# A change to a kernel

A Trainium2 kernel in Tile. Each change is traced through the code before it is run; then its result is given, and at the end why.

## The inputs

From the reference program:

~~~python
kernel_name = 'mk_recurrent_d1_jaxref_r4_19e06c'
def setup_inputs(seed: int=0):
    np.random.seed(seed)
    _w = jnp.asarray
    def _L0_attn_setup():
        import jax, jax.numpy as jnp
        import numpy as np
        EMBED_DIM = 256
        NUM_HEADS = 16
        CONTEXT = 250
        MAX_PERIOD = 10000.0
        HEAD_DIM = EMBED_DIM // NUM_HEADS
        def _apply_rope(q, k):
            B, H, T, D = q.shape
            ds = jnp.arange(D // 2, dtype=jnp.float32)
            freqs = jnp.exp(ds * (-np.log(MAX_PERIOD) * 2.0 / D))
            ts = jnp.arange(T, dtype=jnp.float32)
            ang = ts[:, None] * freqs[None, :]
            cos = jnp.cos(ang)
            sin = jnp.sin(ang)
            def rot(x):
                xr = x.reshape(B, H, T, D // 2, 2)
                xa, xb = (xr[..., 0], xr[..., 1])
                ya = xa * cos - xb * sin
                yb = xa * sin + xb * cos
                return jnp.stack([ya, yb], axis=-1).reshape(B, H, T, D)
            return (rot(q), rot(k))
        key = jax.random.key(seed)
        k1, k2, k3 = jax.random.split(key, 3)
        B, T = (2, 512)
        query = jax.random.normal(k1, (B, T, EMBED_DIM), jnp.float32)
        in_proj_w = jax.random.normal(k2, (3 * EMBED_DIM, EMBED_DIM), jnp.float32) * EMBED_DIM ** (-0.5)
        out_proj_w = jax.random.normal(k3, (EMBED_DIM, EMBED_DIM), jnp.float32) * EMBED_DIM ** (-0.5)
        return {'query': query, 'in_proj_w': in_proj_w, 'out_proj_w': out_proj_w}
    _L0_attn_in = _L0_attn_setup()
    def _L0_ffn_setup():
        import jax, jax.numpy as jnp
        import numpy as np
        import math
        D_IN = 256
        FEATURES = (1024, 1024, 256)
        BATCH, SEQ = (8, 512)
        def _conn_dense(kernel_bool, x):
            w = jnp.where(kernel_bool, jnp.float32(1.0), jnp.float32(-1.0))
            return x @ w
        key = jax.random.key(seed)
        kx, kk0, kk1, kk2 = jax.random.split(key, 4)
        x = jax.random.normal(kx, (BATCH, SEQ, D_IN), dtype=jnp.float32)
        k0 = jax.random.randint(kk0, (2 * D_IN, FEATURES[0]), 0, 2).astype(jnp.bool_)
        k1 = jax.random.randint(kk1, (FEATURES[0], FEATURES[1]), 0, 2).astype(jnp.bool_)
        k2 = jax.random.randint(kk2, (FEATURES[1], FEATURES[2]), 0, 2).astype(jnp.bool_)
        s0 = jnp.asarray(1.0 / math.sqrt(2 * D_IN), dtype=jnp.float32)
        s1 = jnp.asarray(1.0 / math.sqrt(FEATURES[0]), dtype=jnp.float32)
        s2 = jnp.asarray(1.0 / math.sqrt(FEATURES[1]), dtype=jnp.float32)
        return {'x': x, 'k0': k0, 'k1': k1, 'k2': k2, 's0': s0, 's1': s1, 's2': s2}
    _L0_ffn_in = _L0_ffn_setup()
    _d = {'L0_attn_query': _L0_attn_in['query'], 'L0_attn_in_proj_w': _L0_attn_in['in_proj_w'], 'L0_attn_out_proj_w': _L0_attn_in['out_proj_w'], 'L0_ffn_k0': _L0_ffn_in['k0'], 'L0_ffn_k1': _L0_ffn_in['k1'], 'L0_ffn_k2': _L0_ffn_in['k2'], 'L0_ffn_s0': _L0_ffn_in['s0'], 'L0_ffn_s1': _L0_ffn_in['s1'], 'L0_ffn_s2': _L0_ffn_in['s2']}
    _x0 = _d['L0_attn_query']
    _d['L0_attn_query'] = jax.random.normal(jax.random.fold_in(jax.random.key(seed), 1), (8, 512, 256), dtype=_x0.dtype)
    del _x0
    return _d
~~~

## The kernel

This version passes the check below.

~~~python
import heapq
import itertools
from contextlib import ExitStack
import concourse.bass as bass
import concourse.tile as tile
from concourse import mybir
from concourse.bass import ds, ts
from concourse.masks import make_identity
from concourse._compat import with_exitstack
F32 = mybir.dt.float32
F32R = mybir.dt.float32r
U8 = mybir.dt.uint8
AF = mybir.ActivationFunctionType
ALU = mybir.AluOpType
HEADS = 16
CONTEXT = 250
MAX_PERIOD = 10000.0
EPS = 1e-5
MASKED = -1e30
LEAST, MOST = 1e-20, 1e30
@with_exitstack
def tile_attention_times_gated_ffn(
    ctx: ExitStack,
    tc: tile.TileContext,
    x: bass.AP,
    w_qkv: bass.AP,
    w_o: bass.AP,
    k0: bass.AP,
    k1: bass.AP,
    k2: bass.AP,
    s: bass.AP,
    rope: bass.AP,
    out: bass.AP,
):
    nc = tc.nc
    P = 128
    B, T, E = x.shape
    H = HEADS
    D = E // H
    NT = T // P
    EC = E // P
    F0, F1 = k0.shape[1], k1.shape[1]
    NF0, NF1 = F0 // P, F1 // P
    SEEN = (CONTEXT + P) // 2 * 2
    WIN = 3 * P
    NG = H // 4
    assert CONTEXT <= 2 * P and D == 16 and EC == 2 and NT == 4 and NG == 4
    const = ctx.enter_context(tc.tile_pool(name="const", bufs=1))
    xpool = ctx.enter_context(tc.tile_pool(name="xpool", bufs=3))
    one = ctx.enter_context(tc.tile_pool(name="one", bufs=1))
    stacks = ctx.enter_context(tc.tile_pool(name="stacks", bufs=2))
    turned = ctx.enter_context(tc.tile_pool(name="turned", bufs=1))
    work = ctx.enter_context(tc.tile_pool(name="work", bufs=2))
    small = ctx.enter_context(tc.tile_pool(name="small", bufs=4))
    hpool = ctx.enter_context(tc.tile_pool(name="hpool", bufs=1))
    dram = ctx.enter_context(tc.tile_pool(name="dram", bufs=2, space=bass.MemoryType.DRAM))
    PSUM = bass.MemoryType.PSUM
    ps_s = ctx.enter_context(tc.tile_pool(name="ps_s", bufs=2, space=PSUM))
    ps_o = ctx.enter_context(tc.tile_pool(name="ps_o", bufs=1, space=PSUM))
    ps_m = ctx.enter_context(tc.tile_pool(name="ps_m", bufs=3, space=PSUM))
    xs = {}
    def load_x(b, t):
        xs[b, t] = xpool.tile([P, E], F32, tag=f"x{t}", name=f"x_{b}_{t}")
        nc.sync.dma_start(xs[b, t], x[b, ts(t, P), :])
    raw = ctx.enter_context(ExitStack())
    raw_pool = raw.enter_context(tc.tile_pool(name="raw", bufs=1))
    s_sb = const.tile([P, 3], F32, name="s_sb")
    wqkv_sb = const.tile([P, EC, 3 * E], F32, name="wqkv_sb")
    wo_sb = const.tile([P, EC, E], F32, name="wo_sb")
    rope_sb = const.tile([P, 2, T], F32, name="rope_sb")
    kb0 = raw_pool.tile([P, 2 * EC, F0], U8, name="kb0")
    kb1 = raw_pool.tile([P, NF0, F1], U8, name="kb1")
    kb2 = raw_pool.tile([P, NF1, E], U8, name="kb2")
    nc.scalar.dma_start(s_sb, s.partition_broadcast(P))
    nc.scalar.dma_start(kb0, k0.rearrange("(c p) f -> p c f", p=P))
    for t in range(NT):
        load_x(0, t)
    nc.scalar.dma_start(wqkv_sb, w_qkv.rearrange("(c p) f -> p c f", p=P))
    nc.sync.dma_start(rope_sb, rope.rearrange("i p t -> p i t"))
    nc.sync.dma_start(kb1, k1.rearrange("(c p) f -> p c f", p=P))
    nc.sync.dma_start(kb2, k2.rearrange("(c p) f -> p c f", p=P))
    nc.sync.dma_start(wo_sb, w_o.rearrange("(c p) f -> p c f", p=P))
    ident = const.tile([P, P], F32, name="ident")
    make_identity(nc, ident)
    ones = const.tile([P, 1], F32, name="ones")
    nc.gpsimd.memset(ones, 1.0)
    minus_half = const.tile([P, NT], F32, name="minus_half")
    nc.gpsimd.memset(minus_half, -0.5)
    v_pads = []
    for i in range(2):
        vp = const.tile([P, NT, H * (D + 1) + D], F32, name=f"v_pad{i}")
        nc.gpsimd.memset(vp, 1.0)
        v_pads.append(vp)
    counts = const.tile([P, B], F32, name="counts")
    w0_sb = const.tile([P, EC, F0], F32R, name="w0_sb")
    w1_sb = const.tile([P, NF0, F1], F32R, name="w1_sb")
    w2_sb = const.tile([P, NF1, E], F32R, name="w2_sb")
    sgn = const.tile([P, 3], F32, name="sgn")
    sgn2 = const.tile([P, 3], F32, name="sgn2")
    sgnn = const.tile([P, 3], F32, name="sgnn")
    scales = const.tile([P, 2], F32, name="scales")
    def signs():
        nc.vector.tensor_scalar(sgn2, s_sb, 0.0, None, ALU.is_gt)
        nc.vector.tensor_scalar(sgnn, s_sb, 0.0, None, ALU.is_lt)
        nc.vector.tensor_tensor(sgn, sgn2, sgnn, ALU.subtract)
        nc.vector.tensor_scalar(sgn2, sgn, 2.0, None, ALU.mult)
        nc.vector.tensor_scalar(sgnn, sgn, -1.0, None, ALU.mult)
    def make_w0(c):
        nc.vector.tensor_tensor(w0_sb[:, c], kb0[:, c], kb0[:, EC + c], ALU.subtract)
    def make_w1(c, engine):
        if engine is nc.scalar:
            nc.scalar.activation(
                w1_sb[:, c], kb1[:, c], AF.Identity, bias=sgnn[:, 1:2], scale=sgn2[:, 1:2]
            )
        else:
            engine.tensor_scalar(
                w1_sb[:, c], kb1[:, c], sgn2[:, 1:2], sgnn[:, 1:2], ALU.mult, ALU.add
            )
    def make_w2():
        nc.gpsimd.tensor_scalar(w2_sb, kb2, 2.0, -1.0, ALU.mult, ALU.add)
        mag = small.tile([P, 3], F32, tag="mag", name="mag")
        nc.vector.tensor_tensor(mag, s_sb, sgn, ALU.mult)
        nc.vector.tensor_scalar(
            mag[:, 0:1], mag[:, 0:1], 8.0, mag[:, 1:2], ALU.mult, ALU.mult
        )
        nc.vector.tensor_tensor(scales[:, 0:1], mag[:, 0:1], s_sb[:, 2:3], ALU.mult)
        nc.vector.tensor_scalar(scales[:, 1:2], scales[:, 0:1], -1.0, None, ALU.mult)
    SEQ = 42.0
    L1, L2, L3 = 0.87, 3.45, 1.87
    states = {}
    def run(pieces):
        clock, count_, due = 0.0, itertools.count(), []
        def follow(at, more):
            for delay, f in more if isinstance(more, list) else ():
                heapq.heappush(due, (at + delay, next(count_), f))
        for _, cost, f in sorted(pieces, key=lambda piece: piece[0]):
            while due and due[0][0] <= clock:
                at, _, g = heapq.heappop(due)
                follow(at, g())
            more = f()
            clock += cost
            follow(clock, more)
        while due:
            at, _, g = heapq.heappop(due)
            follow(at, g())
    def stats(b):
        st = states[b] = {"v": v_pads[b % 2]}
        mv = small.tile([P, NT, 2], F32, tag="mv", name=f"mv_{b}")
        rstd = small.tile([P, NT], F32, tag="rstd", name=f"rstd_{b}")
        for t in range(NT):
            bn = small.tile([P, 6], F32, tag="bn", name=f"bn_{b}_{t}")
            nc.vector.bn_stats(bn, xs[b, t])
            nc.vector.bn_aggr(mv[:, t, :], bn)
        nc.vector.tensor_scalar(rstd, mv[:, :, 1], EPS, None, ALU.add)
        nc.gpsimd.tensor_tensor(rstd, rstd, minus_half, ALU.pow)
        st["mv"], st["rstd"] = mv, rstd
    def norm(b, t):
        st = states[b]
        xn = st["xn", t] = work.tile([P, E], F32, tag="xn", name=f"xn_{b}_{t}")
        nc.vector.tensor_scalar(
            xn, xs[b, t], st["mv"][:, t, 0:1], st["rstd"][:, t : t + 1],
            ALU.subtract, ALU.mult,
        )
    def turn_x(b, t):
        st = states[b]
        xn = st.pop(("xn", t))
        if t == 0:
            st["xT"] = one.tile([P, EC, T], F32, tag="xT", name=f"xT_{b}")
            for p in "hl":
                st["x" + p] = one.tile([P, EC, T], F32R, tag="x" + p, name=f"x{p}_{b}")
        pt = ps_m.tile([P, EC, P], F32, tag="mm", name=f"xnT_ps_{b}_{t}")
        for c in range(EC):
            nc.tensor.transpose(pt[:, c, :], xn[:, ts(c, P)], ident)
        hi, lo = (st["x" + p][:, :, ts(t, P)] for p in "hl")
        def parts_():
            nc.scalar.mul(hi, pt, sgn[:, 0:1])
            nc.vector.tensor_copy(st["xT"][:, :, ts(t, P)], pt)
        def low():
            nc.vector.scalar_tensor_tensor(
                lo, pt, sgn[:, 0:1], hi.bitcast(F32), ALU.mult, ALU.subtract
            )
        return [(0.0, parts_), (0.5, low)]
    def project_v(b, t):
        st = states[b]
        v = ps_m.tile([P, H, D], F32, tag="mm", name=f"v_ps_{b}_{t}")
        for c in range(EC):
            nc.tensor.matmul(
                v.rearrange("p h d -> p (h d)"),
                st["xT"][:, c, ts(t, P)],
                wqkv_sb[:, c, 2 * E :],
                start=(c == 0),
                stop=(c == EC - 1),
            )
        vs = st["v"][:, t, : H * (D + 1)].rearrange("p (h d) -> p h d", d=D + 1)
        return [(0.0, lambda: nc.scalar.copy(vs[:, :, 0:D], v))]
    def project(b, what, part):
        st = states[b]
        col = E * "qk".index(what) + P * "ab".index(part)
        ps = ps_m.tile([P, T], F32, tag="mm", name=f"{what}{part}_ps_{b}")
        for c in range(EC):
            nc.tensor.matmul(
                ps, wqkv_sb[:, c, ds(col, P)], st["xT"][:, c, :],
                start=(c == 0), stop=(c == EC - 1),
            )
        m = turned.tile(
            [P, 2, T], F32, tag=f"m{part}", name=f"m_{what}{part}_{b}",
            bufs=2 if part == "a" else 1,
        )
        st[what, part] = m
        def times(i):
            nc.vector.tensor_tensor(
                m[:, i], ps, rope_sb[:, i if part == "a" else 1 - i], ALU.mult
            )
        def both():
            times(0)
            times(1)
            if part == "b":
                return [
                    (1.4, lambda: rotate(b, what)),
                    (4.0, lambda: split_hi(b, what)),
                    (5.1, lambda: split_lo(b, what)),
                ]
        return [(0.0, both)]
    def rotate(b, what):
        st = states[b]
        m, n = st[what, "a"], st.pop((what, "b"))
        for i, op in enumerate((ALU.subtract, ALU.add)):
            nc.gpsimd.tensor_tensor(m[:, i], m[:, i], n[:, i], op)
    def to_dram(b, what, part, tile_):
        st = states[b]
        for turn in range(2 if what == "q" else 1):
            if part == 0:
                st["dram", what, turn] = dram.tile(
                    [P, 4, T], F32, tag=f"{what}{turn}", name=f"d{what}{turn}_{b}"
                )
            nc.sync.dma_start(
                st["dram", what, turn][:, ds(2 * (part ^ turn), 2), :], tile_.bitcast(F32)
            )
    def split_hi(b, what):
        st = states[b]
        hi = st["hi"] = turned.tile([P, 2, T], F32R, tag="hi", name=f"{what}h_{b}")
        nc.scalar.copy(hi, st[what, "a"])
        to_dram(b, what, 0, hi)
    def split_lo(b, what):
        st = states[b]
        m = st.pop((what, "a"))
        lo = m.bitcast(F32R)
        nc.vector.tensor_tensor(lo, m, st["hi"].bitcast(F32), ALU.subtract)
        to_dram(b, what, 1, lo)
    def stack(b, g):
        st = states[b]
        for what in ("k0", "q0", "q1"):
            t = stacks.tile([P, T], F32R, tag=what, name=f"{what}_{b}_{g}")
            rows = st["dram", what[0], int(what[1])][32 * g : 32 * g + 32]
            nc.sync.dma_start(t.bitcast(F32), rows.rearrange("p n t -> (p n) t"))
            st[what, g] = t
    def prepare(b):
        if b == 0:
            at = dict(stats=-40, norm=-38, x=-36, k=0, q=3, v=9)
            dx, dp, dv = 1.0, 1.5, 1.5
        else:
            at = dict(stats=9, norm=13.5, x=15, k=21, q=24, v=28)
            dx, dp, dv = 1.3, 1.5, 1.6
            at = {n: SEQ * (b - 1) + f for n, f in at.items()}
        out = [(at["stats"], 0, lambda: stats(b))]
        for t in range(NT):
            out += [
                (at["norm"] + dx * t, 0, lambda t=t: norm(b, t)),
                (at["x"] + dx * t, 0.25, lambda t=t: turn_x(b, t)),
                (at["v"] + dv * t, 0.87, lambda t=t: project_v(b, t)),
            ]
        for what in "kq":
            out += [
                (at[what], 1.75, lambda w=what: project(b, w, "a")),
                (at[what] + dp, 1.75, lambda w=what: project(b, w, "b")),
            ]
        return out
    def layer(b, name, src, w, f, part=0, parts_=1):
        st = states[b]
        nc_in = w.shape[1]
        if f == 0:
            for p in "hl":
                st[name + p] = hpool.tile(
                    [P, NF0, T], F32R, tag=f"{name}{p}", name=f"{name}{p}_{b}"
                )
        if part == 0:
            st["h"] = ps_m.tile([P, T], F32, tag="mm", name=f"h_ps_{b}_{f}")
        ph = st["h"]
        for c in range(nc_in * part // parts_, nc_in * (part + 1) // parts_):
            for i, p in enumerate("hl"):
                nc.tensor.matmul(
                    ph, w[:, c, ts(f, P)], st[src + p][:, c, :],
                    start=(c == 0 and i == 0), stop=(c == nc_in - 1 and i == 1),
                )
        if part + 1 < parts_:
            return
        hi, lo = (st[name + p][:, f, :] for p in "hl")
        def low():
            nc.vector.scalar_tensor_tensor(
                lo, ph, 0.0, hi.bitcast(F32), ALU.max, ALU.subtract
            )
        return [(0.0, lambda: nc.scalar.activation(hi, ph, AF.Relu)), (0.6 if f + 1 < NF0 else 0.0, low)]
    def last(b, t, at_once):
        st = states[b]
        pz = ps_m.tile([P, E], F32, tag="mm", name=f"z_ps_{b}_{t}")
        for c in range(NF1):
            for i, p in enumerate("hl"):
                nc.tensor.matmul(
                    pz, st["h2" + p][:, c, ts(t, P)], w2_sb[:, c, :],
                    start=(c == 0 and i == 0), stop=(c == NF1 - 1 and i == 1),
                )
        gate = st["gate", t] = one.tile([P, E], F32, tag=f"gate{t}", name=f"gate_{b}_{t}")
        den = st["den", t] = one.tile([P, E], F32, tag=f"den{t}", name=f"den_{b}_{t}")
        def ends():
            nc.scalar.activation(den, pz, AF.Exp, scale=scales[:, 1:2])
            nc.vector.tensor_scalar(gate, pz, scales[:, 0:1], None, ALU.mult)
        def add():
            nc.gpsimd.tensor_scalar(den, den, 1.0, None, ALU.add)
            return [(0.9, lambda: gate_ready(b, t))] if at_once else None
        return [(0.0, ends), (0.5, add)]
    def gate_ready(b, t):
        st = states[b]
        gate, den = st["gate", t], st.pop(("den", t))
        nc.vector.reciprocal(den, den)
        return [(1.8, lambda: nc.gpsimd.tensor_tensor(gate, gate, den, ALU.mult))]
    def last_at(b, t):
        return SEQ * (b + 1) + (2 * L1 * (t + 1) + L3 * t if b + 1 < B else L3 * t)
    def finish_ffn(b, t, at_once):
        out = [(last_at(b, t), L3, lambda: last(b, t, at_once))]
        if not at_once:
            out.append((SEQ * (b + 1) + 14.5 + 2.4 * t, 0, lambda: gate_ready(b, t)))
        return out
    def ffn(b):
        now = SEQ * b + (NT * L3 if b == 0 else 0)
        out = []
        for f in range(NF0):
            out.append((now, L1, lambda f=f: layer(b, "h1", "x", w0_sb, f)))
            now += L1
            if f % 2 and b > 0:
                now += L3
        for f in range(NF1):
            for i in range(2):
                out.append(
                    (now, L2 / 2, lambda f=f, i=i: layer(b, "h2", "h1", w1_sb, f, i, 2))
                )
                now += L2 / 2
        return out
    seen = [min(SEEN, T - j * P) for j in range(NT)]
    parts = [[(0, 0)], [(1, 0)], [(2, 0), (3, seen[2])]]
    assert seen[2] + seen[3] == WIN and seen[2] == 2 * P
    steps = [(g, i) for g in range(NG) for i in range(len(parts))]
    pending = []
    def scores(b, g, i):
        st = states[b]
        n = sum(seen[j] for j, _ in parts[i])
        p = probs.tile([P, 4, WIN], F32, tag="p", name=f"p_{b}_{g}_{i}")
        sc = [
            ps_s.tile([P, 2, T], F32, tag="sc", name=f"sc_{b}_{g}_{i}_{half}")
            for half in range(2)
        ]
        for j, off in parts[i]:
            for turn in range(2):
                for r in range(4):
                    row = slice(32 * r, 32 * r + 32)
                    nc.tensor.matmul(
                        sc[r // 2][:, r % 2, ds(off, seen[j])],
                        st["k0", g][row, ts(j, P)],
                        st[f"q{turn}", g][row, ds(j * P, seen[j])],
                        start=(turn == 0),
                        stop=(turn == 1),
                        skip_group_check=True,
                    )
        def exps():
            for half in range(2):
                nc.scalar.activation(
                    p[:, 2 * half : 2 * half + 2, :n], sc[half][:, :, :n], AF.Exp,
                    scale=D ** -0.5,
                )
            return [(1.6, lambda: mask(i, p))]
        return p, exps
    def mask(i, p):
        for j, off in parts[i]:
            block = p[:, :, ds(off, P)]
            nc.gpsimd.affine_select(
                out=block, in_=block, compare_op=ALU.is_ge, fill=0.0,
                base=0, pattern=[[0, 4], [1, P]], channel_multiplier=-1,
            )
            if seen[j] > CONTEXT:
                block = p[:, :, ds(off + CONTEXT, seen[j] - CONTEXT)]
                nc.gpsimd.affine_select(
                    out=block, in_=block, compare_op=ALU.is_ge,
                    fill=0.0, base=-1, pattern=[[0, 4], [-1, seen[j] - CONTEXT]],
                    channel_multiplier=1,
                )
    def values(b, g, i, p):
        st = states[b]
        if i == 0:
            st["po"] = ps_o.tile([P, T], F32, tag="po", name=f"po_{b}_{g}")
        po = st["po"]
        for j, off in parts[i]:
            for r in range(4):
                nc.tensor.matmul(
                    po[32 * r : 32 * r + 32, ds(j * P, seen[j])],
                    st["v"][:, j, ds((4 * g + r) * (D + 1), 2 * D)],
                    p[:, r, ds(off, seen[j])],
                    start=(j == 0),
                    stop=(j == NT - 1),
                    skip_group_check=True,
                )
        if i + 1 == len(parts):
            keep(b, g, po)
    def keep(b, g, po):
        oT = outs.tile([P, T], F32, tag=f"oT{g}", name=f"oT_{b}_{g}")
        nc.scalar.copy(oT, po)
        states[b]["oT", g] = oT
    def flush():
        if pending:
            values(*pending.pop())
    def step(b, g, i):
        p, exps = scores(b, g, i)
        had = len(pending)
        flush()
        pending.append((b, g, i, p))
        return [(-0.7 if had else 0.0, exps)]
    def attention(b):
        first = SEQ * b + (17.5 if b == 0 else 0.0)
        end = SEQ * b + (29.0 if b + 1 == B else SEQ)
        d = (end - first) / len(steps)
        out = []
        for n, (g, i) in enumerate(steps):
            now = first + d * n
            out.append((now, 1.25, lambda g=g, i=i: step(b, g, i)))
            if i == 0:
                before = now - 3 * d + 0.1 if g or b else now - 2.0
                out.append((before, 0, lambda g=g: stack(b, g)))
        if b + 1 == B:
            out.append((end, 0.7, flush))
        return out, end
    def normalise(b, t):
        st = states[b]
        pn = ps_m.tile([P, H, 2 * D], F32, tag="mm", name=f"o_ps_{b}_{t}")
        for g in range(NG):
            nc.tensor.transpose(
                pn[:, 4 * g : 4 * g + 4, :].rearrange("p h d -> p (h d)"),
                st["oT", g][:, ts(t, P)],
                ident,
            )
        if t == 0:
            st["inverse"] = small.tile([P, NT, H], F32, tag="inverse", name=f"inverse_{b}")
        rs = st["inverse"][:, t, :].rearrange("p (h one) -> p h one", one=1)
        o = work.tile([P, H, D], F32, tag="xn", name=f"o_{b}_{t}")
        st["o", t] = o.rearrange("p h d -> p (h d)")
        def divide():
            nc.vector.reciprocal(rs, pn[:, :, D : D + 1])
            nc.vector.tensor_tensor(
                o, pn[:, :, 0:D], rs.to_broadcast([P, H, D]), ALU.mult
            )
        return [(0.0, divide)]
    def turn_o(b, t):
        st = states[b]
        o = st.pop(("o", t))
        pn = ps_m.tile([P, EC, P], F32, tag="mm", name=f"on_ps_{b}_{t}")
        for c in range(EC):
            nc.tensor.transpose(pn[:, c, :], o[:, ts(c, P)], ident)
        if t == 0:
            st["onT"] = one.tile([P, EC, T], F32, tag="onT", name=f"onT_{b}")
        return [
            (0.0, lambda: nc.vector.tensor_copy(st["onT"][:, :, ts(t, P)], pn))
        ]
    def project_o(b, t):
        st = states[b]
        pp = ps_m.tile([P, E], F32, tag="mm", name=f"att_ps_{b}_{t}")
        for c in range(EC):
            nc.tensor.matmul(
                pp, st["onT"][:, c, ts(t, P)], wo_sb[:, c, :],
                start=(c == 0), stop=(c == EC - 1),
            )
        def product():
            y = st["gate", t]
            nc.vector.tensor_tensor(y, pp, y, ALU.mult)
            return [(0.5, store)]
        def store():
            y = st.pop(("gate", t))
            nc.gpsimd.tensor_tensor(y, y, xs[b, t], ALU.add)
            nc.sync.dma_start(out[b, ts(t, P), :], y)
        return [(0.0 if b + 1 < B else 2.5, product)]
    def count(b):
        inverse = states[b]["inverse"].rearrange("p t h -> p (t h)")
        inside = small.tile([P, NT * H], F32, tag="inside", name=f"inside_{b}")
        nc.vector.tensor_scalar(inside, inverse, 1 / MOST, None, ALU.is_ge)
        nc.vector.scalar_tensor_tensor(
            inside, inverse, 1 / LEAST, inside, ALU.is_le, ALU.mult,
            accum_out=counts[:, b : b + 1],
        )
    def finish(b, first):
        out = []
        for t in range(NT):
            t0 = first + 1.5 * t
            t2 = SEQ * (b + 1) + 18.0 + 2.4 * t if b + 1 < B else last_at(b, t + 1) + 0.1
            out += [
                (t0, 0.45, lambda t=t: normalise(b, t)),
                (t0 + 1.4, 0.25, lambda t=t: turn_o(b, t)),
                (t2, 0.87, lambda t=t: project_o(b, t)),
            ]
        out.append((first + 1.5 * NT, 0, lambda: count(b)))
        return out
    probs = outs = None
    def swap():
        nonlocal probs, outs
        raw.close()
        probs = ctx.enter_context(tc.tile_pool(name="probs", bufs=2))
        outs = ctx.enter_context(tc.tile_pool(name="outs", bufs=1))
    everything = [(-41, 0, signs), (-12, 0, make_w2), (-5, 0, swap)]
    for c in range(EC):
        everything.append((-39 + 0.1 * c, 0, lambda c=c: make_w0(c)))
    for c in range(NF0):
        everything.append(
            (-20 + c, 0, lambda c=c: make_w1(c, nc.gpsimd if c % 2 else nc.scalar))
        )
    for b in range(B):
        everything += prepare(b) + ffn(b)
        for t in range(NT):
            everything += finish_ffn(b, t, b + 1 == B)
            if b + 1 < B:
                at = SEQ * (b - 1) + 30.0 if b else 2.0
                everything.append((at + t, 0, lambda b=b, t=t: load_x(b + 1, t)))
        pieces, end = attention(b)
        everything += pieces + finish(b, end + 1.2)
    ET = mybir.EngineType
    with tc.manual_schedule(engines={ET.PE, ET.DVE, ET.Activation, ET.Pool, ET.SP}):
        run(everything)
    total = ps_m.tile([1, B], F32, tag="mm", name="total")
    nc.tensor.matmul(total, ones, counts, start=True, stop=True)
    found_f = small.tile([1, 1], F32, tag="found", name="found_f")
    nc.vector.tensor_reduce(found_f, total, mybir.AxisListType.X, ALU.add)
    whole = small.tile([1, 1], mybir.dt.int32, tag="whole", name="whole")
    nc.vector.tensor_copy(whole, found_f)
    n_rows = P * B * NT * H
    found = nc.values_load(whole[0:1, 0:1], min_val=0, max_val=n_rows)
    def shifted(b, g, t, r, po):
        st = states[b]
        row = slice(32 * r, 32 * r + 32)
        j0 = max(0, t - 2)
        n = (t + 1 - j0) * P
        h = 4 * g + r
        sc = ps_s.tile([P, 2, T], F32, tag="sc", name=f"f_sc_{b}_{t}_{h}")
        for turn in range(2):
            nc.tensor.matmul(
                sc[:, 0, :n],
                st[f"q{turn}", g][row, ts(t, P)],
                st["k0", g][row, ds(j0 * P, n)],
                start=(turn == 0),
                stop=(turn == 1),
            )
        p = probs.tile([P, 4, WIN], F32, tag="p", name=f"f_p_{b}_{t}_{h}")
        x_, e, eT = p[:, 0, :n], p[:, 1, :n], p[:, 2, :]
        nc.scalar.copy(x_, sc[:, 0, :n])
        off = (t - j0) * P
        nc.gpsimd.affine_select(
            out=x_, in_=x_, compare_op=ALU.is_ge, fill=MASKED,
            base=off, pattern=[[-1, n]], channel_multiplier=1,
        )
        nc.gpsimd.affine_select(
            out=x_, in_=x_, compare_op=ALU.is_ge, fill=MASKED,
            base=CONTEXT - 1 - off, pattern=[[1, n]], channel_multiplier=-1,
        )
        top = small.tile([P, 1], F32, tag="top", name=f"f_top_{b}_{t}_{h}")
        nc.vector.tensor_reduce(top, x_, mybir.AxisListType.X, ALU.max)
        nc.vector.tensor_scalar(x_, x_, top, None, ALU.subtract)
        nc.scalar.activation(e, x_, AF.Exp, scale=D ** -0.5)
        pt = ps_s.tile([P, 2, T], F32, tag="sc", name=f"f_pt_{b}_{t}_{h}")
        for j in range(n // P):
            nc.tensor.transpose(pt[:, 0, ts(j, P)], e[:, ts(j, P)], ident)
        nc.scalar.copy(eT[:, :n], pt[:, 0, :n])
        for j in range(n // P):
            nc.tensor.matmul(
                po[32 * r : 32 * r + 32, ts(t, P)],
                st["v"][:, j0 + j, ds(h * (D + 1), 2 * D)],
                eT[:, ts(j, P)],
                start=(j == 0),
                stop=(j == n // P - 1),
            )
    with tc.If(found < n_rows):
        for b in range(B):
            for t in range(NT):
                load_x(b, t)
            run(prepare(b))
            run(ffn(b))
            for t in range(NT):
                run(finish_ffn(b, t, True))
            for g in range(NG):
                stack(b, g)
                po = ps_o.tile([P, T], F32, tag="po", name=f"f_po_{b}_{g}")
                for t in range(NT):
                    for r in range(4):
                        shifted(b, g, t, r, po)
                keep(b, g, po)
            run(finish(b, 0))
def _rope(t, d):
    import numpy as np
    i = np.arange(d // 2, dtype=np.float32)
    freqs = np.exp(i * np.float32(-np.log(MAX_PERIOD) * 2.0 / d)).astype(np.float32)
    ang = np.arange(t, dtype=np.float32)[:, None] * freqs[None, :]
    both = np.stack([np.cos(ang).T, np.sin(ang).T])
    return np.tile(both, (1, HEADS, 1)).astype(np.float32)
def kernel(**inputs):
    import numpy as np
    import concourse.bacc as bacc
    from concourse.bass_utils import run_bass_kernel_spmd
    given = {k: np.asarray(v) for k, v in inputs.items()}
    x = given["L0_attn_query"]
    B, T, E = x.shape
    D = E // HEADS
    pairs = np.arange(E).reshape(HEADS, D // 2, 2).transpose(2, 0, 1).reshape(-1)
    order = np.concatenate([pairs, E + pairs, 2 * E + np.arange(E)])
    laid_out = {
        "x": x,
        "w_qkv": given["L0_attn_in_proj_w"][order].T,
        "w_o": given["L0_attn_out_proj_w"].T,
        "k0": given["L0_ffn_k0"],
        "k1": given["L0_ffn_k1"],
        "k2": given["L0_ffn_k2"],
        "s": np.stack([given[f"L0_ffn_s{i}"].reshape(()) for i in range(3)]),
        "rope": _rope(T, D),
    }
    nc = bacc.Bacc(
        "TRN2", target_bir_lowering=False, num_devices=1, dynamic_dma_scratch_size=1024
    )
    arrays, args = {}, []
    for name, a in laid_out.items():
        a = np.ascontiguousarray(a)
        arrays[f"in_{name}_dram"] = a
        args.append(
            nc.dram_tensor(
                f"in_{name}_dram", a.shape, mybir.dt.from_np(a.dtype), kind="ExternalInput"
            ).ap()
        )
    args.append(nc.dram_tensor("out_dram", (B, T, E), F32, kind="ExternalOutput").ap())
    with tile.TileContext(nc) as tc:
        tile_attention_times_gated_ffn(tc, *args)
    r = run_bass_kernel_spmd(nc, [arrays], core_ids=[0])
    return r.results[0]["out_dram"]
~~~

## The check

Each version is built for the chip and then run in the instruction-level simulator with its race detector on. The run must end, and the outputs must be finite and agree with the reference within bounds. A version can fail by a data race, a semaphore race, a deadlock, NaN or inf, wrong values, a read of memory that it has not written, or a refusal by the build. The simulator fills memory that was never written with NaN and refuses most reads of bytes that still belong to an earlier tile. Tile gives a tile its slot at its first write; tiles of one tag take their slots in the order in which the code first writes them, while other ready work may be reordered; a deadlock over slots is found when the kernel is built. The race detector takes semaphore waits and drains, with what follows from them, as order. Queue order serves between TensorE's matmuls and transposes, except in the row-tile case below; on another engine it does not order a compute instruction's write after an earlier compute instruction's read, whatever the distance. It also counts as data races, when nothing orders them, two engines on one PSUM bank and 32-partition quadrant, reads included; two matmuls from different row tiles of one tiling mode into one bank and quadrant; and two Pool instructions in which different Q7 cores both read or both write the same 16 partitions, the cores being counted from each operand's start partition. A wait on an engine's compute instruction covers its earlier compute instructions. Most reads of SBUF or PSUM bytes last written under another tensor's name are refused, padding included.

## Change 1, to the kernel above

~~~diff
--- before.py
+++ after.py
@@ -328,7 +328,7 @@
     def finish_ffn(b, t, at_once):
         out = [(last_at(b, t), L3, lambda: last(b, t, at_once))]
         if not at_once:
-            out.append((SEQ * (b + 1) + 14.5 + 2.4 * t, 0, lambda: gate_ready(b, t)))
+            out.append((SEQ * (b + 1) + 27.5 + 3.5 * t, 0, lambda: gate_ready(b, t)))
         return out
     def ffn(b):
         now = SEQ * b + (NT * L3 if b == 0 else 0)
@@ -422,20 +422,26 @@
         flush()
         pending.append((b, g, i, p))
         return [(-0.7 if had else 0.0, exps)]
-    def attention(b):
-        first = SEQ * b + (17.5 if b == 0 else 0.0)
-        end = SEQ * b + (29.0 if b + 1 == B else SEQ)
-        d = (end - first) / len(steps)
+    def attention(b, among):
+        first, end = SEQ * b + (17.5 if b == 0 else 0.0), ends_at(b)
+        inside = sorted((at, cost) for at, cost, _ in among if first <= at < end)
+        whole = sum(cost for _, cost in inside)
+        times, done = [], 0.0
+        for at, cost in inside:
+            if len(times) < len(steps) and done * len(steps) >= whole * len(times):
+                times.append(at - 0.01)
+            done += cost
         out = []
         for n, (g, i) in enumerate(steps):
-            now = first + d * n
-            out.append((now, 1.25, lambda g=g, i=i: step(b, g, i)))
+            out.append((times[n], 1.25, lambda g=g, i=i: step(b, g, i)))
             if i == 0:
-                before = now - 3 * d + 0.1 if g or b else now - 2.0
+                before = times[n - 3] + 0.01 if g else first - (10.0 if b else 2.0)
                 out.append((before, 0, lambda g=g: stack(b, g)))
         if b + 1 == B:
             out.append((end, 0.7, flush))
-        return out, end
+        return out
+    def ends_at(b):
+        return SEQ * b + (29.0 if b + 1 == B else SEQ)
     def normalise(b, t):
         st = states[b]
         pn = ps_m.tile([P, H, 2 * D], F32, tag="mm", name=f"o_ps_{b}_{t}")
@@ -496,7 +502,7 @@
         out = []
         for t in range(NT):
             t0 = first + 1.5 * t
-            t2 = SEQ * (b + 1) + 18.0 + 2.4 * t if b + 1 < B else last_at(b, t + 1) + 0.1
+            t2 = SEQ * (b + 1) + 31.0 + 3.5 * t if b + 1 < B else last_at(b, t + 1) + 0.1
             out += [
                 (t0, 0.45, lambda t=t: normalise(b, t)),
                 (t0 + 1.4, 0.25, lambda t=t: turn_o(b, t)),
@@ -522,10 +528,11 @@
         for t in range(NT):
             everything += finish_ffn(b, t, b + 1 == B)
             if b + 1 < B:
-                at = SEQ * (b - 1) + 30.0 if b else 2.0
+                at = SEQ * b + 1.5 if b else 2.0
                 everything.append((at + t, 0, lambda b=b, t=t: load_x(b + 1, t)))
-        pieces, end = attention(b)
-        everything += pieces + finish(b, end + 1.2)
+        everything += finish(b, ends_at(b) + 1.2)
+    for b in range(B):
+        everything += attention(b, everything)
     ET = mybir.EngineType
     with tc.manual_schedule(engines={ET.PE, ET.DVE, ET.Activation, ET.Pool, ET.SP}):
         run(everything)
~~~

### Trace

1. The diff, hunk by hunk.
 - `finish_ffn`: `gate_ready(b, t)` moves from `14.5 + 2.4 * t` to `27.5 + 3.5 * t` past `SEQ * (b + 1)`. Touches tags `gate{t}` and `den{t}` (pool `one`, one slot each).
 - `attention`: step times come from costs of the other pieces. Touches `stacks` (2 slots), `sc`, `p`, `po`. `ends_at(b)` is split out.
 - `finish`: `project_o(b, t)` moves from `18.0 + 2.4 * t` to `31.0 + 3.5 * t` for b < 7. Touches `onT` (pool `one`, one slot), `gate{t}`, `xs`, `mm`.
 - Main loop: `load_x(b + 1, t)` moves to `SEQ * b + 1.5 + t` for b > 0. Touches `x{t}` (3 slots). Attention pieces are added last.

2. Does `gate_ready` still precede `product`? Its reciprocal is at 27.5 + 3.5t, and the Pool multiply follows 1.8 cost units later. `project_o` is at 31 + 3.5t. The h2 halves lie at 14.44 + 1.725k and cost 1.725 each. For t=0 those at 28.24 and 29.965 add 3.45; for t=3 (38 to 41.5) those at 38.59 and 40.315 add 3.45. Both exceed 1.8, so `while due and due[0][0] <= clock` issues the multiply first.

3. Are `gate{t}` and `den{t}` free for the next batch? `store(b, 3)` follows position 41.5. The next `last(b+1, 3)` is at 42 + 12.57, and `last(b+1, 0)` is at 42 + 1.74. For the last batch, `last_at(7, 0)` = 336 while `project_o(6, 3)` is at 335.5 and uses tag `gate3`; `gate3` is rewritten only at 341.61. In order.

4. `load_x`: x of b+1 arrives at offset 1.5 to 4.5 of window b, and `stats(b+1)` is at offset 9. With three slots, x of b+3 at SEQ*(b+2) + 1.5 + t needs `store(b, t)`, near SEQ*(b+1) + 31 + 3.5t. For t=3 that is 46.5 against 41.5 relative to SEQ*(b+1). The 0.5 cost-unit delay is covered by later pieces. Closed.

5. Are twelve step times always produced? Window of b=0 is [17.5, 42): costs are 24.15 for fourteen halves, 0.5, 7 and 3.48, total 35.13, or 2.93 per step. The first inside piece is `turn_x(1, 2)` at 17.6, so times[0] = 17.59, after `stack(0, 0)` at 15.5. A middle window totals 59.8, or 4.98 per step; times[0] is 42b − 0.01. Window b=7 totals 6.96 + 15.53 + 7.48 + 2.8 = 32.77, or 2.73 per step; threshold 11 (30.04) is met at offset 27.5, where 31.04 is done. No piece costs more than 1.87, so one append per piece keeps up, and `times[n]` exists for n = 0..11.

6. Does the stacking order hold? `stack(b, g)` for g > 0 is just after step (g−1, 0), when group g−2's last step has been issued, so two slots serve. `stack(b, 0)` for b > 0 is at offset 32 of the previous window. The projection `q b` is at 25.5; halves at 26.515, 28.24, 29.965 and 31.69 plus the v pieces exceed the 5.1 delay of `split_lo`, so the DRAM copies are written first. If step 8 of the previous batch were later than offset 32, the DMA would merely wait on SP for a PE instruction that needs nothing behind it on SP: its stack is already issued. Step 8 needs 39.9 of cost done, about offset 30. No trouble there.

7. Does `keep(b, 3)` precede `normalise(b, 0)`? The last values are flushed by the next batch's step at 42(b+1) − 0.01, and `normalise` is at 42(b+1) + 1.2. For b=7 `flush` is at 323 and `normalise` at 324.2. Fine.

8. Does `onT`, with its single slot, stay in order? `st["onT"] = one.tile(... tag="onT")` is first written by `turn_o(b, 0)`'s DVE `tensor_copy` and read by all four `project_o(b, t)`. For b < 6: `project_o(b, 3)` is at 42(b+1) + 41.5, and `turn_o(b+1, 0)` is at 42(b+2) + 2.6. In order, by 3.1.
 For b=6: `project_o(6, t)` is at 42·7 + 31 + 3.5t = 325, 328.5, 332, 335.5. For b=7, `ends_at(7)` = 294 + 29 = 323, so `finish` starts at 324.2 and `turn_o(7, 0)` is at 324.2 + 1.4 = 325.6.
 So `onT_7` is first written before `project_o(6, 1)`, `(6, 2)` and `(6, 3)` read `onT_6`. Before the change the last reader was at 294 + 25.2 = 319.2, ahead of 325.6.

9. Does that only stall, or does it close a cycle? The DVE copy into `onT_7` needs the slot of `onT_6`, released only after PE's matmuls of `project_o(6, 3)` at 335.5. `manual_schedule` names PE and DVE, so `run` fixes both orders. Between 325.6 and 335.5 PE must issue h2 halves at 326.515 onward, `normalise(7, 1..3)`, `turn_o(7, 1..3)` and `project_o(6, 1..2)`. All use tag `mm` from `ps_m`, `bufs=3`. One slot is held by `on_ps_7_0`, whose only reader is the blocked copy. The others need DVE readers: `low` for `h_ps`, `divide` for `o_ps`, `product` for `att_ps`. Those issued after the copy stand behind it on DVE, which is strict FIFO. After at most two more tiles PE has no `mm` slot and never reaches `project_o(6, 3)`. The cycle is DVE copy → PE matmul → `mm` slot → DVE.

10. Could another fault be met earlier? The slot conflict is a matter of the fixed order, found at build, before any simulated race or value. No operand, shape or memory size changes.

11. Weighing: gates, x slots, step times and stacks hold. The certain fault is `onT` at the tail, where batch 7's shortened window (29 instead of 42) places `turn_o(7, 0)` at 325.6 ahead of three `project_o(6, t)`. The forecast is a deadlock over slots reported when the kernel is built.

Verdict before the run: it deadlocks (chance of passing: 4 in 100).

### Result

The version deadlocked.

~~~text
DeadlockException: Deadlock detected!
Tile onT_7_6483 (needed by I-6484, InstTensorCopy from kernel.py::474) is waiting for a slot of tag 'onT' of pool 'one' (bufs=1); all of that tag's slots are held by onT_6_5945.
If the tiles on a line above must be live at the same time, raise bufs= for their tag or give some of them another tag.
  line 646, in kernel: with tile.TileContext(nc) as tc:
~~~

## Trying a fix

Steps 8 and 9 found this: the message's `onT_7_6483` is batch 7's tile, awaited by the DVE copy I-6484, and `onT_6_5945` holds the single slot. Batch 6 alone needs `project_o`, and `gate_ready` before it, ahead of `turn_o(7, 0)`; other batches keep the new times.

~~~diff
--- before.py
+++ after.py
@@ -329,5 +329,6 @@
         out = [(last_at(b, t), L3, lambda: last(b, t, at_once))]
         if not at_once:
-            out.append((SEQ * (b + 1) + 27.5 + 3.5 * t, 0, lambda: gate_ready(b, t)))
+            at = 27.5 + 3.5 * t if b + 2 < B else 14.5 + 2.4 * t
+            out.append((SEQ * (b + 1) + at, 0, lambda: gate_ready(b, t)))
         return out
     def ffn(b):
@@ -503,5 +504,6 @@
         for t in range(NT):
             t0 = first + 1.5 * t
-            t2 = SEQ * (b + 1) + 31.0 + 3.5 * t if b + 1 < B else last_at(b, t + 1) + 0.1
+            late = 31.0 + 3.5 * t if b + 2 < B else 18.0 + 2.4 * t
+            t2 = SEQ * (b + 1) + late if b + 1 < B else last_at(b, t + 1) + 0.1
             out += [
                 (t0, 0.45, lambda t=t: normalise(b, t)),
~~~

`project_o(6, 3)` returns to 319.2, before 325.6, and two h2 halves cover each gate's 1.8 delay. Window 7 now totals about 36.25; threshold 11 is met before the half at offset 28.24, so twelve times exist. Step 3 falls near 299.59, so `keep(7, 0)` must wait for `normalise(6, 3)` at 299.7; PE needs nothing behind that ScalarE copy, so it should only stall. That inversion is the main risk. Chance of passing: 77 in 100.

The patched version passed the check.

The run confirms that the `onT` order is mended and that the stall forecast for `keep(7, 0)` closes no cycle at build. It proves neither hunk alone, and the patched version was not run on a chip. The patch cures the fault for the check; it gives up the later gates and output projections for batch 6. Placing the four `turn_o(7, t)` after 335.5 instead would mean moving `normalise(7, t)` too, since its four `o` tiles share the two `xn` slots; that was not tried.

## Why change 1 failed

The deciding rule comes from the check and the message: a tile gets its slot at its first write, so the last reader of the previous tile of a one-slot tag must not depend on anything behind that write. Before the change every such reader was placed ahead of it. The message does not list why PE never reaches `project_o(6, 1)`, but the code shows it: `turn_o(7, 1)`, at 327.1 and so ahead of it on PE, reads `o_7_1`, which `divide` writes on DVE behind the blocked copy. Step 9 named only the `mm` slots and missed this dependency, which closes the cycle without them.

On a chip. The build stops while the instructions are being ordered, so no program exists and nothing reaches a chip.

The trace in hindsight. Step 8 decided it, by comparing 325.6 with 328.5, 332 and 335.5.

Step 6 is false in "about offset 30": in a middle window the threshold is 39.87. At offset 28 the cost done is 39.04, and the v piece makes it 39.91, so step 8 lands at 28.23. In the first window it lands at 31.68, still before the stack at 32.

Step 9 is false in "h2 halves at 326.515 onward": the first half after 325.6 is at 294 + 31.69 = 325.69.

The trace did not compare `keep(7, 0)` with `normalise(6, 3)`, both on tag `oT0`. In the patched version the first is placed at 299.59 and the second at 299.7, and the pass shows that this inversion is harmless there.

The result shows that the build stops at the `onT` conflict. The passing run supports the closures of steps 4, 6 and 7, which the patch leaves as they were; the counts of step 5 for window 7 changed with it.

To carry over. When a hand-ordered schedule moves the readers of a one-slot tile later, compare the last reader's position with the next tile's first write for every batch. Where the write comes first, it deadlocks only if the reader waits for that write or for something behind it. The last pair needs its own check where the final window is shorter than the others.
